# Rebalancing the state-scan readout pairs between the Vector and GpSimd engines, with new ring depths and accumulation slots

A Trainium2 kernel in raw Bass, reviewed for correctness before it was run.

## The reference

~~~python
import numpy as np
import jax
import jax.numpy as jnp
def _softmax(x, axis=-1):
    return jax.nn.softmax(x, axis=axis)
def _gelu(x):
    return jax.nn.gelu(x, approximate=True)
def _silu(x):
    return jax.nn.silu(x)
def _sigmoid(x):
    return jax.nn.sigmoid(x)
def _layernorm(x, axis=-1, eps=1e-05):
    m = jnp.mean(x, axis=axis, keepdims=True)
    v = jnp.var(x, axis=axis, keepdims=True)
    return (x - m) / jnp.sqrt(v + eps)
def _scatter_add(tgt, idx, src, axis=0):
    return tgt.at[idx].add(src)
def _segment_sum(src, seg, n):
    return jax.ops.segment_sum(src, seg, n)
kernel_name = 'mk_cond_seq_d2_seqx_r2_f2e8d7'
def setup_inputs(seed: int=0):
    np.random.seed(seed)
    _w = jnp.asarray
    def _rec_inputs():
        import jax
        import jax.numpy as jnp
        _rk = jax.random.key(seed)
        x = -0.0002928 + 1 * jax.random.normal(jax.random.fold_in(_rk, 1), (64, 128, 512), jnp.float32)
        _lenS = 128 - jax.random.randint(jax.random.fold_in(_rk, 7), (64,), 0, max(1, 128 // 4) + 1, jnp.int32)
        _lenS2 = 128 - jax.random.randint(jax.random.fold_in(_rk, 8), (64,), 0, max(1, 128 // 4) + 1, jnp.int32)
        cond_2048 = 0.0061147 + 1.02565 * jax.random.normal(jax.random.fold_in(_rk, 11), (64, 1024), jnp.float32)
        _validS = jnp.arange(128)[None, :] < _lenS[:, None]
        _validS2 = jnp.arange(128)[None, :] < _lenS2[:, None]
        _causal = jnp.tril(jnp.ones((128, 128), dtype=bool))
        mask_BxS_ik0 = jnp.where(jnp.broadcast_to(_validS[:, :], (64, 128)), 0, 1).astype(jnp.int32)
        return (x, cond_2048, mask_BxS_ik0)
    x, cond_2048, mask_BxS_ik0 = _rec_inputs()
    def _L0_cond_setup():
        import jax, jax.numpy as jnp
        import numpy as np
        D = 512
        DI = 1024
        N = 16
        DT_RANK = 64
        D_CONV = 4
        EPS = 1e-05
        def _layernorm(x, g, b):
            mu = jnp.mean(x, axis=-1, keepdims=True)
            var = jnp.mean((x - mu) ** 2, axis=-1, keepdims=True)
            return (x - mu) * jax.lax.rsqrt(var + EPS) * g + b
        def _mamba(xn, in_proj_w, conv_w, conv_b, x_proj_w, dt_proj_w, dt_proj_b, A_log, D_param, out_proj_w):
            b, sl, _ = xn.shape
            xz = jnp.einsum('bsd,ed->bse', xn, in_proj_w)
            x_in, z = jnp.split(xz, 2, axis=-1)
            xt = jnp.transpose(x_in, (0, 2, 1))
            u = jax.lax.conv_general_dilated(xt, conv_w[:, None, :], (1,), [(D_CONV - 1, 0)], feature_group_count=DI, dimension_numbers=('NCH', 'OIH', 'NCH')) + conv_b[None, :, None]
            u = jax.nn.silu(jnp.transpose(u, (0, 2, 1)))
            x_dbl = jnp.einsum('bsd,ed->bse', u, x_proj_w)
            dt_r, B, C = jnp.split(x_dbl, [DT_RANK, DT_RANK + N], axis=-1)
            dt = jax.nn.softplus(jnp.einsum('bsr,dr->bsd', dt_r, dt_proj_w) + dt_proj_b)
            A = -jnp.exp(A_log)
            def step(h, inp):
                dt_t, B_t, C_t, u_t = inp
                dA = jnp.exp(dt_t[:, :, None] * A)
                h = h * dA + (dt_t * u_t)[:, :, None] * B_t[:, None, :]
                y = jnp.einsum('bdn,bn->bd', h, C_t)
                return (h, y)
            seq = (jnp.transpose(dt, (1, 0, 2)), jnp.transpose(B, (1, 0, 2)), jnp.transpose(C, (1, 0, 2)), jnp.transpose(u, (1, 0, 2)))
            h0 = jnp.zeros((b, DI, N), xn.dtype)
            _, ys = jax.lax.scan(step, h0, seq)
            y = jnp.transpose(ys, (1, 0, 2)) + u * D_param
            y = y * jax.nn.silu(z)
            return jnp.einsum('bsd,ed->bse', y, out_proj_w)
        key = jax.random.key(seed)
        ks = jax.random.split(key, 16)
        s = lambda fan: 1.0 / np.sqrt(fan)
        inp = {'x': jax.random.normal(ks[0], (2, 1024, D), jnp.float32), 'c': jax.random.normal(ks[1], (2, 2 * D), jnp.float32), 'ln_g': jnp.ones((D,), jnp.float32), 'ln_b': jnp.zeros((D,), jnp.float32), 'ada_w': jax.random.normal(ks[2], (3 * D, 2 * D), jnp.float32) * s(2 * D), 'ada_b': jnp.zeros((3 * D,), jnp.float32), 'in_proj_w': jax.random.normal(ks[3], (2 * DI, D), jnp.float32) * s(D), 'conv_w': jax.random.normal(ks[4], (DI, D_CONV), jnp.float32) * s(D_CONV), 'conv_b': jnp.zeros((DI,), jnp.float32), 'x_proj_w': jax.random.normal(ks[5], (DT_RANK + 2 * N, DI), jnp.float32) * s(DI), 'dt_proj_w': jax.random.normal(ks[6], (DI, DT_RANK), jnp.float32) * s(DT_RANK), 'dt_proj_b': jax.random.uniform(ks[7], (DI,), jnp.float32, -4.0, -2.0), 'A_log': jnp.tile(jnp.log(jnp.arange(1, N + 1, dtype=jnp.float32)), (DI, 1)), 'D_param': jnp.ones((DI,), jnp.float32), 'out_proj_w': jax.random.normal(ks[8], (D, DI), jnp.float32) * s(DI)}
        return inp
    _L0_cond_all = _L0_cond_setup()
    _L0_cond_in = {k: v for k, v in _L0_cond_all.items() if k in ('ln_g', 'ln_b', 'ada_w', 'ada_b', 'in_proj_w', 'conv_w', 'conv_b', 'x_proj_w', 'dt_proj_w', 'dt_proj_b', 'A_log', 'D_param', 'out_proj_w')}
    del _L0_cond_all
    def _L1_cond_setup():
        import jax, jax.numpy as jnp
        import numpy as np
        H = 16
        LN_EPS = 1e-05
        def _layernorm(x, scale, bias):
            mu = jnp.mean(x, axis=-1, keepdims=True)
            var = jnp.var(x, axis=-1, keepdims=True)
            return (x - mu) * jax.lax.rsqrt(var + LN_EPS) * scale + bias
        key = jax.random.key(seed)
        ks = jax.random.split(key, 8)
        B, T, D, E = (4, 2048, 512, 1024)
        s = 0.02
        return {'x': jax.random.normal(ks[0], (B, T, D), jnp.float32), 'emb': jax.random.normal(ks[1], (B, E), jnp.float32), 'src_mask': jax.random.randint(ks[2], (B, T), 0, 2).astype(jnp.int32), 'norm_scale': jnp.ones((D,), jnp.float32), 'norm_bias': jnp.zeros((D,), jnp.float32), 'Wq': jax.random.normal(ks[3], (D, D), jnp.float32) * s, 'bq': jnp.zeros((D,), jnp.float32), 'Wk': jax.random.normal(ks[4], (D, D), jnp.float32) * s, 'bk': jnp.zeros((D,), jnp.float32), 'Wv': jax.random.normal(ks[5], (D, D), jnp.float32) * s, 'bv': jnp.zeros((D,), jnp.float32), 'film_emb_W': jax.random.normal(ks[6], (E, 2 * D), jnp.float32) * s, 'film_emb_b': jnp.zeros((2 * D,), jnp.float32), 'film_norm_scale': jnp.ones((D,), jnp.float32), 'film_norm_bias': jnp.zeros((D,), jnp.float32), 'film_out_W': jax.random.normal(ks[7], (D, D), jnp.float32) * s, 'film_out_b': jnp.zeros((D,), jnp.float32)}
    _L1_cond_all = _L1_cond_setup()
    _L1_cond_in = {k: v for k, v in _L1_cond_all.items() if k in ('norm_scale', 'norm_bias', 'Wq', 'bq', 'Wk', 'bk', 'Wv', 'bv', 'film_emb_W', 'film_emb_b', 'film_norm_scale', 'film_norm_bias', 'film_out_W', 'film_out_b')}
    del _L1_cond_all
    return {'x': x, 'cond_2048': cond_2048, 'mask_BxS_ik0': mask_BxS_ik0, 'L0_cond_ln_g': _L0_cond_in['ln_g'], 'L0_cond_ln_b': _L0_cond_in['ln_b'], 'L0_cond_ada_w': _L0_cond_in['ada_w'], 'L0_cond_ada_b': _L0_cond_in['ada_b'], 'L0_cond_in_proj_w': _L0_cond_in['in_proj_w'], 'L0_cond_conv_w': _L0_cond_in['conv_w'], 'L0_cond_conv_b': _L0_cond_in['conv_b'], 'L0_cond_x_proj_w': _L0_cond_in['x_proj_w'], 'L0_cond_dt_proj_w': _L0_cond_in['dt_proj_w'], 'L0_cond_dt_proj_b': _L0_cond_in['dt_proj_b'], 'L0_cond_A_log': _L0_cond_in['A_log'], 'L0_cond_D_param': _L0_cond_in['D_param'], 'L0_cond_out_proj_w': _L0_cond_in['out_proj_w'], 'L1_cond_norm_scale': _L1_cond_in['norm_scale'], 'L1_cond_norm_bias': _L1_cond_in['norm_bias'], 'L1_cond_Wq': _L1_cond_in['Wq'], 'L1_cond_bq': _L1_cond_in['bq'], 'L1_cond_Wk': _L1_cond_in['Wk'], 'L1_cond_bk': _L1_cond_in['bk'], 'L1_cond_Wv': _L1_cond_in['Wv'], 'L1_cond_bv': _L1_cond_in['bv'], 'L1_cond_film_emb_W': _L1_cond_in['film_emb_W'], 'L1_cond_film_emb_b': _L1_cond_in['film_emb_b'], 'L1_cond_film_norm_scale': _L1_cond_in['film_norm_scale'], 'L1_cond_film_norm_bias': _L1_cond_in['film_norm_bias'], 'L1_cond_film_out_W': _L1_cond_in['film_out_W'], 'L1_cond_film_out_b': _L1_cond_in['film_out_b']}
def reference(x, cond_2048, mask_BxS_ik0, L0_cond_ln_g, L0_cond_ln_b, L0_cond_ada_w, L0_cond_ada_b, L0_cond_in_proj_w, L0_cond_conv_w, L0_cond_conv_b, L0_cond_x_proj_w, L0_cond_dt_proj_w, L0_cond_dt_proj_b, L0_cond_A_log, L0_cond_D_param, L0_cond_out_proj_w, L1_cond_norm_scale, L1_cond_norm_bias, L1_cond_Wq, L1_cond_bq, L1_cond_Wk, L1_cond_bk, L1_cond_Wv, L1_cond_bv, L1_cond_film_emb_W, L1_cond_film_emb_b, L1_cond_film_norm_scale, L1_cond_film_norm_bias, L1_cond_film_out_W, L1_cond_film_out_b):
    import jax
    import jax.numpy as jnp
    def _L0_cond_ref(x, c, ln_g, ln_b, ada_w, ada_b, in_proj_w, conv_w, conv_b, x_proj_w, dt_proj_w, dt_proj_b, A_log, D_param, out_proj_w):
        import jax, jax.numpy as jnp
        import numpy as np
        D = 512
        DI = 1024
        N = 16
        DT_RANK = 64
        D_CONV = 4
        EPS = 1e-05
        def _layernorm(x, g, b):
            mu = jnp.mean(x, axis=-1, keepdims=True)
            var = jnp.mean((x - mu) ** 2, axis=-1, keepdims=True)
            return (x - mu) * jax.lax.rsqrt(var + EPS) * g + b
        def _mamba(xn, in_proj_w, conv_w, conv_b, x_proj_w, dt_proj_w, dt_proj_b, A_log, D_param, out_proj_w):
            b, sl, _ = xn.shape
            xz = jnp.einsum('bsd,ed->bse', xn, in_proj_w)
            x_in, z = jnp.split(xz, 2, axis=-1)
            xt = jnp.transpose(x_in, (0, 2, 1))
            u = jax.lax.conv_general_dilated(xt, conv_w[:, None, :], (1,), [(D_CONV - 1, 0)], feature_group_count=DI, dimension_numbers=('NCH', 'OIH', 'NCH')) + conv_b[None, :, None]
            u = jax.nn.silu(jnp.transpose(u, (0, 2, 1)))
            x_dbl = jnp.einsum('bsd,ed->bse', u, x_proj_w)
            dt_r, B, C = jnp.split(x_dbl, [DT_RANK, DT_RANK + N], axis=-1)
            dt = jax.nn.softplus(jnp.einsum('bsr,dr->bsd', dt_r, dt_proj_w) + dt_proj_b)
            A = -jnp.exp(A_log)
            def step(h, inp):
                dt_t, B_t, C_t, u_t = inp
                dA = jnp.exp(dt_t[:, :, None] * A)
                h = h * dA + (dt_t * u_t)[:, :, None] * B_t[:, None, :]
                y = jnp.einsum('bdn,bn->bd', h, C_t)
                return (h, y)
            seq = (jnp.transpose(dt, (1, 0, 2)), jnp.transpose(B, (1, 0, 2)), jnp.transpose(C, (1, 0, 2)), jnp.transpose(u, (1, 0, 2)))
            h0 = jnp.zeros((b, DI, N), xn.dtype)
            _, ys = jax.lax.scan(step, h0, seq)
            y = jnp.transpose(ys, (1, 0, 2)) + u * D_param
            y = y * jax.nn.silu(z)
            return jnp.einsum('bsd,ed->bse', y, out_proj_w)
        ada = jnp.einsum('bc,ec->be', jax.nn.silu(c), ada_w) + ada_b
        shift, scale, gate = jnp.split(ada, 3, axis=1)
        xn = _layernorm(x, ln_g, ln_b)
        xn = xn * (1.0 + scale[:, None, :]) + shift[:, None, :]
        x_ssm = _mamba(xn, in_proj_w, conv_w, conv_b, x_proj_w, dt_proj_w, dt_proj_b, A_log, D_param, out_proj_w)
        return x + gate[:, None, :] * x_ssm
    def _L1_cond_ref(x, emb, src_mask, norm_scale, norm_bias, Wq, bq, Wk, bk, Wv, bv, film_emb_W, film_emb_b, film_norm_scale, film_norm_bias, film_out_W, film_out_b):
        import jax, jax.numpy as jnp
        import numpy as np
        H = 16
        LN_EPS = 1e-05
        def _layernorm(x, scale, bias):
            mu = jnp.mean(x, axis=-1, keepdims=True)
            var = jnp.var(x, axis=-1, keepdims=True)
            return (x - mu) * jax.lax.rsqrt(var + LN_EPS) * scale + bias
        B, T, D = x.shape
        dh = D // H
        xn = _layernorm(x, norm_scale, norm_bias)
        q = xn @ Wq + bq
        k = xn @ Wk + bk
        v = xn @ Wv + bv
        mask = (src_mask == 1)[:, :, None]
        k = jnp.where(mask, -jnp.inf, k)
        v = jnp.where(mask, 0.0, v)
        q = q.reshape(B, T, H, dh).transpose(0, 2, 1, 3)
        k = k.reshape(B, T, H, dh).transpose(0, 2, 1, 3)
        v = v.reshape(B, T, H, dh).transpose(0, 2, 1, 3)
        q = jax.nn.softmax(q, axis=-1)
        k = jax.nn.softmax(k, axis=2)
        attn = jnp.einsum('bhse,bhsd->bhed', k, v)
        y = jnp.einsum('bhtd,bhed->bhte', q, attn)
        y = y.transpose(0, 2, 1, 3).reshape(B, T, D)
        emb_out = jax.nn.silu(emb) @ film_emb_W + film_emb_b
        scale, shift = jnp.split(emb_out, 2, axis=-1)
        h = _layernorm(y, film_norm_scale, film_norm_bias) * (1.0 + scale[:, None, :]) + shift[:, None, :]
        h = jax.nn.silu(h) @ film_out_W + film_out_b
        return x + h
    x = _L0_cond_ref(x, cond_2048, L0_cond_ln_g, L0_cond_ln_b, L0_cond_ada_w, L0_cond_ada_b, L0_cond_in_proj_w, L0_cond_conv_w, L0_cond_conv_b, L0_cond_x_proj_w, L0_cond_dt_proj_w, L0_cond_dt_proj_b, L0_cond_A_log, L0_cond_D_param, L0_cond_out_proj_w)
    x = _L1_cond_ref(x, cond_2048, mask_BxS_ik0, L1_cond_norm_scale, L1_cond_norm_bias, L1_cond_Wq, L1_cond_bq, L1_cond_Wk, L1_cond_bk, L1_cond_Wv, L1_cond_bv, L1_cond_film_emb_W, L1_cond_film_emb_b, L1_cond_film_norm_scale, L1_cond_film_norm_bias, L1_cond_film_out_W, L1_cond_film_out_b)
    return x
_drawn_inputs = setup_inputs
def setup_inputs(seed=0):
    import zlib
    import numpy as np
    out = dict(_drawn_inputs(seed))
    spreads = {'L0_cond_ln_g': (1.0, 0.2),
     'L0_cond_ln_b': (0.0, 0.1),
     'L0_cond_ada_b': (0.0, 0.1),
     'L0_cond_conv_b': (0.0, 0.1),
     'L0_cond_D_param': (1.0, 0.2),
     'L1_cond_norm_scale': (1.0, 0.2),
     'L1_cond_norm_bias': (0.0, 0.1),
     'L1_cond_bq': (0.0, 0.372),
     'L1_cond_bk': (0.0, 0.8),
     'L1_cond_bv': (0.0, 0.1),
     'L1_cond_film_emb_b': (0.0, 0.1),
     'L1_cond_film_norm_scale': (1.0, 0.2),
     'L1_cond_film_norm_bias': (0.0, 0.296),
     'L1_cond_film_out_b': (0.0, 0.1)}
    factors = {}
    for name, (base, spread) in spreads.items():
        noise = np.random.default_rng([zlib.crc32(name.encode()), seed]).standard_normal(out[name].shape)
        drawn = base * np.exp(spread * noise) if base else spread * noise
        out[name] = jnp.asarray(drawn.astype(out[name].dtype))
    for name, factor in factors.items():
        out[name] = (out[name] * factor).astype(out[name].dtype)
    return out
~~~

## The kernel before

This version passed the check below.

Parts that the change does not touch are left out, as marked.

~~~python
from contextlib import ExitStack
import concourse.bass as bass
from concourse import mybir
F32 = mybir.dt.float32
I32 = mybir.dt.int32
ALU = mybir.AluOpType
ACT = mybir.ActivationFunctionType
AX = mybir.AxisListType
P = 128
D = 512
DI = 1024
NST = 16
RANK = 64
TAPS = 4
COND = 1024
HD = 32
EPS = 1e-5
KD = D // P
KI = DI // P
GB = 2
GT = GB * P
UNITS = NST * 4
XD = RANK + 2 * NST
def wait(eng, sem, value):
    if isinstance(value, int) and value <= 0:
        return
    eng.wait_ge(sem, value)
def sp_wait(sp, sem, value):
    wait(sp, sem, value)
    sp.nop(nofuse=True)
KINDS = "GDGDDGDD"
D_PAIRS = [p for p, kind in enumerate(KINDS) if kind == "D"]
G_PAIRS = [p for p, kind in enumerate(KINDS) if kind == "G"]
ND, NGP = len(D_PAIRS), len(G_PAIRS)
D_ACC = [6, 10, 11, 15, 17]
G_ACC = [7, 12, 17]
G_LAG = 3
SIDE = [
    ("Z", 0, 0, [0, 0, 2, 2]),
    ("DT", 1, 0, [2]),
    ("Z", 1, 0, [3, 4, 5, 5]),
    ("XI", 2, 1, [7, 8, 8, 9]),
    ("O", 0, -1, [9, 10, 12, 13, 13, 14, 14, 15]),
    ("CV", 1, 1, [16, 16, 18, 18]),
    ("DT", 2, 0, [18]),
    ("XI", 3, 1, [19, 20, 20, 21]),
    ("O", 1, -1, [24, 24, 25, 25, 26, 27, 28, 29]),
    ("CV", 2, 1, [29, 30, 30, 32]),
    ("DT", 3, 0, [33]),
    ("CV", 3, 1, [33, 34, 34, 35]),
    ("Z", 2, 0, [37, 37, 39, 40]),
    ("Z", 3, 0, [40, 41, 41, 42]),
    ("XP", 0, 1, [44, 45, 45, 46]),
    ("XN", 0, 2, [48]),
    ("XN", 1, 2, [48]),
    ("DT", 0, 1, [50]),
    ("XI", 0, 2, [51, 52, 52, 53]),
    ("XI", 1, 2, [55, 56, 56, 57]),
    ("CV", 0, 2, [57, 58, 59, 60]),
]
BANKS = 3
SIGS = ("Z", "CV", "DT")
PARTS = {"Z": 4, "O": 8, "XI": 4, "CV": 4, "XP": 4, "DT": 1, "XN": 1}
Z_BLOCK = [(0, 0), (1, 0), (0, 1), (1, 1)]
A_AFTER = {"Z": 2, "CV": 2, "DT": 2, "XN": 2, "XI": 2, "XP": 2}
DT_COPY = 6
D_AFTER = {"Z": 4, "CV": 4, "DT": 4, "O": 2}
G_AFTER = {"O": 4}
YZ_AT = [18, 34, 50, 66]
YT_AT = [20, 36, 52, 68]
YF_AT = [22, 38, 54, 70]
DMM_AT = [6, 22, 38, 54]
Q_STATS, Q_AGGR, Q_RSTD, Q_NMR, Q_XHAT = 34, 35, 38, 40, 42
B_RING = 4
A_RING = 4
C_RING = 4
PAIRS = UNITS // 2
FAR = 1e30
def mamba(nc, ctx, NG, W, C, io):
    def sb(name, shape, dt=F32):
        return ctx.enter_context(nc.sbuf_tensor(name, shape, dt))
    def sem(name):
        return ctx.enter_context(nc.semaphore(name))
    x_in = sb("x_in", [P, GB, D])
    stats = sb("stats", [P, GB, 6])
    mv = sb("mv", [P, GB, 2])
    lnv = sb("lnv", [P, GB])
    rstd = sb("rstd", [P, GB])
    nmr = sb("nmr", [P, GB])
    xnF = [sb(f"xnF{i}", [P, KD, GT]) for i in range(2)]
    xin = [sb(f"xin{i}", [P, 2, GB, TAPS - 1 + P]) for i in range(2)]
    u = [sb(f"u{i}", [P, KI, GT]) for i in range(2)]
    tmp = [sb(f"tmp{i}", [P, D]) for i in range(2)]
    xd = sb("xd", [XD + 1, GT])
    dt = [sb(f"dt{i}", [P, 2, GT]) for i in range(2)]
    du = [sb(f"du{i}", [P, 2, GT]) for i in range(2)]
    bc = sb("bc", [P, 2, NST, GT])
    dbu = [sb(f"dbu{i}", [P, 2, 2, GT]) for i in range(B_RING)]
    hS = [sb(f"hS{i}", [P, 2, 2, GT]) for i in range(2)]
    hC = [sb(f"hC{i}", [P, 2, 2, GT]) for i in range(C_RING)]
    zs = sb("zs", [P, GB, D])
    yz = sb("yz", [P, GB, 2 * P])
    yzF = [[sb(f"yzF{j}{i}", [P, 2, GB, P]) for i in range(2 if j < 2 else 1)] for j in range(4)]
    gb = sb("gb", [P, D])
    xres = sb("xres", [P, D])
    bank = [ctx.enter_context(nc.psum_tensor(f"side{i}", [P, 512], F32)) for i in range(BANKS)]
    dA = ctx.enter_context(nc.psum_tensor("dA", [P, A_RING, 2, GT], F32))
    Y = ctx.enter_context(nc.psum_tensor("Y", [P, GB, 2 * P], F32))
    x_loaded, xres_loaded, gate_loaded, x1_stored, b_stored = (
        sem(n) for n in ("x_loaded", "xres_loaded", "gate_loaded", "x1_stored", "b_stored"))
    b_loaded = [sem(f"b_loaded{k}") for k in range(4)]
    c_loaded = [sem(f"c_loaded{k}") for k in range(4)]
    init_done, dA_ready, dbu_ready, scan_done, hcD_done, hcP_done, yD_done, yP_done = (
        sem(n) for n in ("init_done", "dA_ready", "dbu_ready", "scan_done", "hcD_done", "hcP_done", "yD_done", "yP_done"))
    bn_done, stats_done, lnv_done, rstd_done, neg_done, nmr_done, xhat_done = (
        sem(n) for n in ("bn_done", "stats_done", "lnv_done", "rstd_done", "neg_done", "nmr_done", "xhat_done"))
    filled = {k: sem("filled_" + k) for k in PARTS}
    xn_done, xin_done, u_done, xd_done, dt_done, zs_done, og_done = (
        sem(n) for n in ("xn_done", "xin_done", "u_done", "xd_done", "dt_done", "zs_done", "og_done"))
    step0, step1, sig_done = ({k: sem(f"{s}_{k}") for k in SIGS} for s in ("step0", "step1", "sig"))
    du_done, dtc_done, dmm_done, yz_done, yt_done, yzf_done, x1_done = (
        sem(n) for n in ("du_done", "dtc_done", "dmm_done", "yz_done", "yt_done", "yzf_done", "x1_done"))
    PER_GROUP = {"Z": 4, "XN": 2, "XI": 4, "CV": 4, "XP": 1, "DT": 4, "O": 2}
    EMPTIED = {"Z": zs_done, "XN": xn_done, "XI": xin_done, "CV": u_done, "XP": xd_done, "DT": dtc_done, "O": og_done}
    def nth(kind, j, g):
        return g * PER_GROUP[kind] + (j + 1)
    def inside(at, d):
        return 0 <= at + d < NG
    def side_at(at):
        return [(kind, j, d, slots) for kind, j, d, slots in SIDE if inside(at, d)]
    def sigs_at(at):
        return [(kind, j, d) for kind, j, d, _ in side_at(at) if kind in SIGS]
    FIRST = -2
    side_base = {at: sum(len(side_at(i)) for i in range(FIRST, at)) for at in range(FIRST, NG + 1)}
    sig_base = {at: sum(len(sigs_at(i)) for i in range(FIRST, at)) for at in range(FIRST, NG + 1)}
    def earlier(back, c, at, g, listed):
        own = listed(at)
        i, a = c - back, at
        while i < 0:
            a -= 1
            if a < FIRST:
                return None
            i += len(listed(a))
        kind, j, d = listed(a)[i][:3]
        return kind, j, g + (d + a - at)
    def bank_freed(eng, g, q):
        old, go = (q - A_RING, g) if q >= A_RING else (q - A_RING + UNITS, g - 1)
        j, p = old // NST, old % NST // 2
        if KINDS[p] == "D":
            wait(eng, hcD_done, go * 4 * ND + (j * ND + D_PAIRS.index(p) + 1))
        else:
            wait(eng, scan_done, go * UNITS + (old + 1))
    def over_groups(eng, body):
        for at in (-2, -1, 0):
            body(at, at)
        with eng.Fori(0, (NG - 4) // 2) as i:
            body(i * 2 + 1, 1)
            body(i * 2 + 2, 2)
        for at in range(NG - 3, NG + 1):
            body(at, at)
    block = ctx.enter_context(nc.Block())
    @block.sync
    def _(sp):
        def load_b(sp, g, k):
            sp_wait(sp, dbu_ready, g * PAIRS - 8 + 2 * (k + 1))
            sp.dma_start(bc[:, 0, 4 * k:4 * k + 4, :], io["b"][4 * k:4 * k + 4, :].partition_broadcast(P)).then_inc(b_loaded[k], 16)
        def load_c(sp, g, k):
            sp_wait(sp, hcD_done, g * 4 * ND - ND + sum(i <= 2 * k + 1 for i in D_PAIRS))
            sp_wait(sp, hcP_done, g * 4 * NGP - NGP + sum(i <= 2 * k + 1 for i in G_PAIRS))
            sp.dma_start(bc[:, 1, 4 * k:4 * k + 4, :],
                         io["b"][NST + 4 * k:NST + 4 * k + 4, :].partition_broadcast(P)).then_inc(c_loaded[k], 16)
        def residual(sp, gq, b):
            n = gq * GB + b
            sp_wait(sp, x1_done, n)
            sp.dma_start(gb[:, :], io["gate"][bass.ds(n, 1), :].rearrange("b d -> (b d)").partition_broadcast(P)).then_inc(gate_loaded, 16)
            sp_wait(sp, x1_stored, n * 16)
            sp.dma_start(xres[:, :], io["x"][bass.ds(n, 1), :, :].rearrange("b t d -> (b t) d")).then_inc(xres_loaded, 16)
        def keep(sp, gq, b):
            n = gq * GB + b
            sp_wait(sp, x1_done, n + 1)
            sp.dma_start(io["x1"][bass.ds(n, 1), :, :].rearrange("b t d -> (b t) d"), xres[:, :]).then_inc(x1_stored, 16)
        def body(g, at):
            ge, gp, gq = g + 2, g + 1, g - 1
            if inside(at, 2):
                sp_wait(sp, filled["XN"], ge * 2)
                sp.dma_start(x_in[:, :, :], io["x"][bass.ds(ge * GB, GB), :, :].rearrange("b t d -> t b d")).then_inc(x_loaded, 16)
            if inside(at, 0):
                load_c(sp, g, 3)
            if inside(at, -1):
                for b in range(GB):
                    residual(sp, gq, b)
                    keep(sp, gq, b)
            if inside(at, 1):
                sp_wait(sp, xd_done, gp + 1)
                for k in range(4):
                    sp_wait(sp, b_loaded[k], 16 * gp)
                    sp_wait(sp, c_loaded[k], 16 * gp)
                sp.dma_start(io["b"], xd[RANK:XD, :]).then_inc(b_stored, 16)
                sp_wait(sp, b_stored, 16 * gp + 16)
                load_b(sp, gp, 0)
                load_b(sp, gp, 1)
                load_c(sp, gp, 0)
                load_b(sp, gp, 2)
                load_c(sp, gp, 1)
                load_b(sp, gp, 3)
                load_c(sp, gp, 2)
        over_groups(sp, body)
        sp.wait_ge(x1_stored, 16 * NG * GB)
    @block.tensor
    def _(pe):
        def accumulate(src):
            for n in range(2):
                for k in range(2):
                    for b in range(GB):
                        last = pe.matmul(Y[:, b, k * P:(k + 1) * P], src[:, n, k, b * P:(b + 1) * P], C["ident"][:, :],
                                         start=False, stop=False, is_transpose=True, skip_group_check=True)
            return last
        def vector_pair(g, j, m):
            i = j * ND + m
            wait(pe, hcD_done, g * 4 * ND + (i + 1))
            accumulate(hC[i % C_RING]).then_inc(yD_done, 1)
        def gpsimd_pair(g, j, m):
            i = j * NGP + m
            wait(pe, hcP_done, g * 4 * NGP + (i + 1))
            accumulate(hS[i % 2]).then_inc(yP_done, 1)
        def skip_term(g, j, par):
            wait(pe, yzf_done, g * 4 + j)
            wait(pe, u_done, g * 4 + (j + 1))
            for b in range(GB):
                for k in range(2):
                    last = pe.matmul(Y[:, b, k * P:(k + 1) * P], u[par][:, 2 * j + k, b * P:(b + 1) * P],
                                     W["skip"][:, 2 * j + k, :], start=(b == 0 and k == 0), stop=False, skip_group_check=True)
            last.then_inc(dmm_done, 1)
        def turn_y(g, j):
            wait(pe, yz_done, g * 4 + (j + 1))
            out = Y[:, :, :].rearrange("p b c -> p (b c)")
            for k in range(2):
                for b in range(GB):
                    s = (k * GB + b) * P
                    last = pe.transpose(out[:, s:s + P], yz[:, b, k * P:(k + 1) * P], C["ident"][:, :])
            last.then_inc(yt_done, 1)
        def piece(kind, j, out, part, own, par):
            half, two = part // 2, (2 * (part % 2), 2 * (part % 2) + 1)
            if kind == "Z":
                b, hf = Z_BLOCK[j]
                last = pe.matmul(out[:, :], xnF[par][:, part, b * P:(b + 1) * P],
                                 W["in"][:, part, DI + hf * D:DI + (hf + 1) * D], start=(part == 0), stop=(part == KD - 1))
            elif kind == "O":
                if part == 0:
                    wait(pe, yzf_done, own * 4 + 4)
                last = pe.matmul(out[:, :], yzF[part // 2][par if part < 4 else 0][:, part % 2, j, :], W["out"][:, part, :], start=(part == 0), stop=(part == KI - 1))
            elif kind == "XN":
                wait(pe, xhat_done, own * GB + GB)
                for e in range(2):
                    for b in range(GB):
                        s, k = (e * GB + b) * P, 2 * j + e
                        last = pe.transpose(out[:, s:s + P], x_in[:, b, k * P:(k + 1) * P], C["ident"][:, :])
            elif kind == "XI":
                if part == 0:
                    wait(pe, xn_done, own * 2 + 2)
                e = 2 * j + half
                for k in two:
                    last = pe.matmul(out[:, half * GT:(half + 1) * GT], W["in"][:, k, e * P:(e + 1) * P],
                                     xnF[par][:, k, :], start=(k == 0), stop=(k == KD - 1))
            elif kind == "CV":
                if part == 0:
                    wait(pe, xin_done, own * 4 + (j + 1))
                e = 2 * j + half
                for t in two:
                    last = pe.matmul(out[:, half * GT:(half + 1) * GT].rearrange("p (b t) -> p b t", b=GB),
                                     W["conv"][:, e, t, :], xin[j % 2][:, half, :, t:t + P], start=(t == 0), stop=(t == TAPS - 1))
            elif kind == "XP":
                if part == 0:
                    wait(pe, u_done, own * 4 + 4)
                for k in (2 * part, 2 * part + 1):
                    last = pe.matmul(out[0:XD, 0:GT], W["x"][:, k, 0:XD], u[par][:, k, :], start=(k == 0), stop=(k == KI - 1))
            elif kind == "DT":
                wait(pe, xd_done, own + 1)
                for i in range(2):
                    e = 2 * j + i
                    last = pe.matmul(out[:, i * GT:(i + 1) * GT], W["dt"][:, e * P:(e + 1) * P], xd[:, :], start=True, stop=True)
            if part == PARTS[kind] - 1:
                last.then_inc(filled[kind], 1)
        def body(g, at):
            side = side_at(at)
            for q in range(UNITS):
                for j in range(4):
                    t = YT_AT[j]
                    if q == t % UNITS and inside(at, -(t // UNITS)):
                        turn_y(g - t // UNITS, j)
                for j in range(4):
                    if q == DMM_AT[j] and inside(at, 0):
                        skip_term(g, j, at % 2)
                for j in range(4):
                    for m in range(ND):
                        t = 16 * j + D_ACC[m]
                        if q == t % UNITS and inside(at, -(t // UNITS)):
                            vector_pair(g - t // UNITS, j, m)
                    for m in range(NGP):
                        t = 16 * j + G_ACC[m]
                        if q == t % UNITS and inside(at, -(t // UNITS)):
                            gpsimd_pair(g - t // UNITS, j, m)
                for c, (kind, j, d, slots) in enumerate(side):
                    for part in range(PARTS[kind]):
                        if q == slots[part]:
                            if part == 0:
                                old = earlier(BANKS, c, at, g, side_at)
                                if old:
                                    wait(pe, EMPTIED[old[0]], nth(*old))
                            piece(kind, j, bank[(side_base[at] + c) % BANKS], part, g + d, (at + d) % 2)
        pe.wait_ge(init_done, 6)
        over_groups(pe, body)
    @block.scalar
    def _(act):
        act.preload_act_table_set("natural_log_exp_and_others")
        act.wait_ge(init_done, 6)
        def decay(g, q, e):
            j, n = q // NST, q % NST
            last = act.activation(dA[:, q % A_RING, e, :], dt[j % 2][:, e, :], ACT.Exp, scale=C["A"][:, 2 * j + e, n:n + 1])
            if e == 1:
                last.then_inc(dA_ready, 1)
        def simple(kind, j, src, own, par):
            wait(act, filled[kind], nth(kind, j, own))
            if kind == "XN":
                wait(act, filled["Z"], own * 4 - 4)
                for part in range(2):
# ... lines 327 to 396 left out
                stages(q, 1, 1)
                stages(q, 0, 0)
                for (kind, j, d, end, bk, s, off), of, go in side:
                    if kind == "DT" and q == end + DT_COPY - off:
                        copy_dt(j, bank[bk], go + d)
                    if kind in ("XN", "XI", "XP") and q == end + A_AFTER[kind] - off:
                        simple(kind, j, bank[bk], go + d, (of + d) % 2)
                for j in range(4):
                    t = YF_AT[j]
                    if q == t % UNITS and inside(at, -(t // UNITS)):
                        take_y(g - t // UNITS, j, (at - t // UNITS) % 2)
                if inside(at, 2) and q == Q_RSTD:
                    wait(act, stats_done, g + 3)
                    act.activation(lnv[:, :], mv[:, :, 1], ACT.Ln, bias=C["eps"][:, 0:1]).then_inc(lnv_done, 1)
                    wait(act, lnv_done, g + 3)
                    act.activation(rstd[:, :], lnv[:, :], ACT.Exp, scale=-0.5).then_inc(rstd_done, 1)
                if inside(at, 2) and q == Q_NMR:
                    wait(act, rstd_done, g + 3)
                    act.activation(mv[:, :, 0], mv[:, :, 0], ACT.Copy, scale=-1.0).then_inc(neg_done, 1)
                    wait(act, neg_done, g + 3)
                    for b in range(GB):
                        last = act.activation(nmr[:, b:b + 1], mv[:, b, 0:1], ACT.Copy, scale=rstd[:, b:b + 1])
                    last.then_inc(nmr_done, 1)
                if inside(at, 2) and q == Q_XHAT:
                    wait(act, nmr_done, g + 3)
                    for b in range(GB):
                        act.activation(x_in[:, b, :], x_in[:, b, :], ACT.Identity, scale=rstd[:, b:b + 1],
                                       bias=nmr[:, b:b + 1]).then_inc(xhat_done, 1)
        over_groups(act, body)
    @block.vector
    def _(dve):
        for i in range(2):
            dve.memset(dt[i][:, :, :].rearrange("p e (b t) -> p (e b) t", b=GB)[:, :, 0:1], FAR).then_inc(init_done, 1)
            dve.memset(xin[i][:, :, :, 0:TAPS - 1], 0.0).then_inc(init_done, 1)
        dve.memset(xd[XD:XD + 1, :], 1.0).then_inc(init_done, 1)
        dve.memset(W["dt"][RANK:XD, :], 0.0).then_inc(init_done, 1)
        dve.wait_ge(init_done, 6)
        def readout(g, j, m):
            p, i = D_PAIRS[m], j * ND + m
            n, k = 2 * p, 2 * p % A_RING
            wait(dve, scan_done, g * UNITS + (16 * j + n + 2))
            if j == 0:
                wait(dve, c_loaded[p // 2], 16 * g + 16)
            wait(dve, yD_done, g * 4 * ND + (i - C_RING + 1))
            dve.tensor_tensor(hC[i % C_RING][:, :, :, :], dA[:, k:k + 2, :, :],
                              bc[:, 1, n:n + 2, :].unsqueeze(2).broadcast_to([P, 2, 2, GT]), ALU.mult).then_inc(hcD_done, 1)
        def gate_y(g, j):
            wait(dve, yP_done, g * 4 * NGP + NGP * (j + 1))
            wait(dve, yD_done, g * 4 * ND + ND * (j + 1))
            wait(dve, zs_done, g * 4 + 2 * (j // 2 + 1))
            wait(dve, yt_done, g * 4 + j)
            s = (j % 2) * 2 * P
            dve.tensor_tensor(yz[:, :, :], Y[:, :, :], zs[:, :, s:s + 2 * P], ALU.mult).then_inc(yz_done, 1)
        def side_dve(kind, j, src, t, own, par):
            if kind in SIGS:
                wait(dve, sig_done[kind], nth(kind, j, own))
            else:
                wait(dve, filled[kind], nth(kind, j, own))
            if kind == "Z":
                b, hf = Z_BLOCK[j]
                wait(dve, yz_done, own * 4 + 2 * hf)
                dve.tensor_tensor(zs[:, b, :], src[:, :], t[:, :], ALU.mult).then_inc(zs_done, 1)
            elif kind == "O":
                wait(dve, gate_loaded, own * 32 + 16 * (j + 1))
                dve.tensor_tensor(gb[:, :], src[:, :], gb[:, :], ALU.mult).then_inc(og_done, 1)
            elif kind == "CV":
                wait(dve, dmm_done, own * 4 - 8 + (j + 1))
                wait(dve, filled["XP"], own - 1)
                for e in range(2):
                    last = dve.scalar_tensor_tensor(u[par][:, 2 * j + e, :], src[:, e * GT:(e + 1) * GT],
                                                    C["cb"][:, 2 * j + e:2 * j + e + 1], t[:, e * GT:(e + 1) * GT],
                                                    ALU.add, ALU.mult)
                last.then_inc(u_done, 1)
            elif kind == "DT":
                dve.scalar_tensor_tensor(src[:, :], src[:, :], 0.0, t[:, :], ALU.max, ALU.add).then_inc(dt_done, 1)
                wait(dve, dt_done, own * 4 + (j + 1))
                wait(dve, dbu_ready, own * PAIRS + 8 * (j - 1))
                dve.tensor_tensor(du[j % 2][:, :, :].rearrange("p e t -> p (e t)"), src[:, :],
                                  u[par][:, 2 * j:2 * j + 2, :].rearrange("p e t -> p (e t)"), ALU.mult).then_inc(du_done, 1)
        def work(at, off):
            side, s = [], 0
            for c, (kind, j, d, slots) in enumerate(side_at(at)):
                side.append((kind, j, d, slots[-1], (side_base[at] + c) % BANKS, s if kind in SIGS else 0, off))
                s += kind in SIGS
            return side
        def body(g, at):
            late = [(e, at - 1, g - 1) for e in (work(at - 1, UNITS) if at > FIRST else [])]
            side = late + [(e, at, g) for e in work(at, 0)]
            for q in range(UNITS):
                j, n = q // NST, q % NST
                if inside(at, 2) and q == Q_AGGR:
                    wait(dve, bn_done, g * GB + 3 * GB)
                if inside(at, 0):
                    wait(dve, dA_ready, g * UNITS + (q + 1))
                    wait(dve, dbu_ready, g * PAIRS + (q // 2 + 1))
                    p, half = n // 2, n % 2
                    if KINDS[p] == "D":
                        out = dA[:, q % A_RING, :, :]
                    else:
                        i = j * NGP + G_PAIRS.index(p)
                        if half == 0:
                            wait(dve, yP_done, g * 4 * NGP + (i - 1))
                        out = hS[i % 2][:, half, :, :]
                    dve.tensor_tensor_scan(out.rearrange("p e t -> p (e t)"), dA[:, q % A_RING, :, :].rearrange("p e t -> p (e t)"),
                                           dbu[(q // 2) % B_RING][:, q % 2, :, :].rearrange("p e t -> p (e t)"),
                                           0.0, ALU.mult, ALU.add).then_inc(scan_done, 1)
                    if KINDS[p] == "D" and half == 1:
                        readout(g, j, D_PAIRS.index(p))
                for j in range(4):
                    t = YZ_AT[j]
                    if q == t % UNITS and inside(at, -(t // UNITS)):
                        gate_y(g - t // UNITS, j)
                if inside(at, 2) and q == Q_STATS:
                    wait(dve, x_loaded, g * 16 + 48)
                    for b in range(GB):
                        dve.bn_stats(stats[:, b, :], x_in[:, b, :]).then_inc(bn_done, 1)
                if inside(at, 2) and q == Q_AGGR:
                    for b in range(GB):
                        last = dve.bn_aggr(mv[:, b, :], stats[:, b, :])
                    last.then_inc(stats_done, 1)
                for (kind, j, d, end, bk, s, off), of, go in side:
                    if kind in D_AFTER and q == end + D_AFTER[kind] - off:
                        side_dve(kind, j, bank[bk], tmp[(sig_base[of] + s) % 2], go + d, (of + d) % 2)
        over_groups(dve, body)
    @block.gpsimd
    def _(gps):
        def scale_b(g, p):
            j, n = p // 8, 2 * (p % 8)
            wait(gps, scan_done, g * UNITS + 2 * (p - B_RING + 1))
            if p < 8 and p % 2 == 0:
                wait(gps, b_loaded[p // 2], 16 * g + 16)
            if p % 8 == 0:
                wait(gps, du_done, g * 4 + (j + 1))
            gps.tensor_tensor(dbu[p % B_RING][:, :, :, :], du[j % 2][:, :, :].unsqueeze(1).broadcast_to([P, 2, 2, GT]),
                              bc[:, 0, n:n + 2, :].unsqueeze(2).broadcast_to([P, 2, 2, GT]), ALU.mult).then_inc(dbu_ready, 1)
        def readout(g, j, m):
            p, i = G_PAIRS[m], j * NGP + m
            n = 2 * p
            wait(gps, scan_done, g * UNITS + (16 * j + n + 2))
            if j == 0:
                wait(gps, c_loaded[p // 2], 16 * g + 16)
            h = hS[i % 2][:, :, :, :]
            gps.tensor_tensor(h, h, bc[:, 1, n:n + 2, :].unsqueeze(2).broadcast_to([P, 2, 2, GT]), ALU.mult).then_inc(hcP_done, 1)
        def body(g, at):
            for p in range(PAIRS):
                if inside(at, 0):
                    scale_b(g, p)
                for j in range(4):
                    for m in range(NGP):
                        t = 8 * j + G_PAIRS[m] + G_LAG
                        if p == t % PAIRS and inside(at, -(t // PAIRS)):
                            readout(g - t // PAIRS, j, m)
                for kind, j, d, slots in SIDE:
                    if kind == "O" and (slots[-1] + G_AFTER[kind]) // 2 + 2 == p and inside(at, d):
                        n = (g + d) * GB + j
                        wait(gps, og_done, n + 1)
                        wait(gps, xres_loaded, n * 16 + 16)
                        gps.tensor_tensor(xres[:, :], xres[:, :], gb[:, :], ALU.add).then_inc(x1_done, 1)
        over_groups(gps, body)
def attention(nc, ctx, NG, C, io):
    def sb(name, shape, dt=F32):
        return ctx.enter_context(nc.sbuf_tensor("p3_" + name, shape, dt))
    def sem(name):
        return ctx.enter_context(nc.semaphore(name))
    MASKED = -3.0e38
    NH = D // HD
    wk, wv, wq, wo = (sb(n, [P, KD, D]) for n in ("wk", "wv", "wq", "wo"))
    bv, bq, bo = (sb(n, [P, D]) for n in ("bv_all", "bq_all", "bo_all"))
    cols = sb("ncols", [P, 3, KD])
    heads = sb("heads", [P, P])
    x_in = sb("x1_in", [P, GB, D])
    stats = sb("stats1", [P, GB, 6])
    mv = sb("mv1", [P, GB, 2])
    rstd = sb("rstd1", [P, 2, GB])
    xhat = sb("xhat1", [P, GB, D])
    xnF = sb("xnF1", [P, KD, GT])
    mask_i = sb("mask_i", [P, GT], I32)
    mask_f = sb("mask_f", [P, GT])
    k_e = sb("k_e", [P, KD, GT])
    kmax = sb("kmax", [P, KD, GB])
    ksum = sb("ksum", [P, KD, GB])
    v = sb("v", [P, GB, D])
    q = sb("q", [P, GB, D])
    qmax = sb("qmax", [P, GB, NH])
    qsum = sb("qsum", [P, GB, NH])
    kT = sb("kT", [P, GB, D])
    qF = sb("qF", [P, GB, KD, P])
    at = sb("at", [P, GB, KD, P])
    y = sb("y", [P, GB, D])
    yst = sb("yst", [P, GB, 6])
    ymv = sb("ymv", [P, GB, 2])
    yr = sb("yr", [P, 2, GB])
    yhat = sb("yhat", [P, GB, D])
    hp = sb("hp", [P, GB, D])
    ht = sb("ht", [P, GB, D])
    hF = sb("hF", [P, GB, D])
    xr = sb("xr", [P, GB, D])
    banks = [[ctx.enter_context(nc.psum_tensor(f"pair{i}{b}", [P, 512], F32)) for b in range(2)] for i in range(4)]
    names = ("w_in x_loaded mask_loaded xr_loaded out_stored "
             "bn_a st_a lnv_a rstd_a ln1_done xn_done mask_done k_emptied kmax_r kneg_done e_done rk_done es_done v_done "
             "q_emptied qmax_done qsub_done qe_done qsum_r rq_done kT_done qF_done at_done y_emptied bn_b st_b lnv_b rstd_b "
             "yhat_done hp_done h_step hsig_done hF_done xb_done f_done").split()
    s = {n: sem("p3_" + n) for n in names}
    f = {n: sem("p3_filled_" + n) for n in ("XN", "K", "V", "Q", "ET", "QT", "AT", "Y", "HT", "F")}
    def over_groups(eng, body):
        def peeled(g):
            body(g, g + 2 < NG, 0 <= g + 1 < NG, 0 <= g < NG, 0 <= g - 1)
        for g in range(-2, 2):
            peeled(g)
        with eng.Fori(0, NG - 4) as i:
            body(i + 2, True, True, True, True)
        for g in range(NG - 2, NG + 1):
            peeled(g)
    block = ctx.enter_context(nc.Block())
    @block.sync
    def _(sp):
        def load_weights():
            for w, name in ((wk, "Wk"), (wv, "Wv"), (wq, "Wq"), (wo, "Wo")):
                sp.dma_start(w[:, :, :], io[name].rearrange("(k p) n -> p k n", p=P)).then_inc(s["w_in"], 16)
            for t, name in ((bv, "bv"), (bq, "bq"), (bo, "bo")):
                sp.dma_start(t[:, :], io[name].partition_broadcast(P)).then_inc(s["w_in"], 16)
            for n, name in enumerate(("n_g", "n_b", "bk")):
                sp.dma_start(cols[:, n, :], io[name]).then_inc(s["w_in"], 16)
            sp.dma_start(heads[:, :], io["heads"]).then_inc(s["w_in"], 16)
        def body(g, S, A, B, Cc):
            sg, a, c = g + 2, g + 1, g - 1
            if S:
                sp_wait(sp, s["ln1_done"], sg * GB)
                sp.dma_start(x_in[:, :, :], io["x1"][bass.ds(sg * GB, GB), :, :].rearrange("b t d -> t b d")).then_inc(s["x_loaded"], 16)
            if isinstance(g, int) and g == -2:
                load_weights()
            if A:
                sp_wait(sp, s["mask_done"], a)
                sp.dma_start(mask_i[:, :].rearrange("p (b t) -> p b t", b=GB),
                             io["mask"][bass.ds(a * GB, GB), :].partition_broadcast(P)).then_inc(s["mask_loaded"], 16)
            if Cc:
                sp_wait(sp, s["out_stored"], c * 16)
                sp.dma_start(xr[:, :, :], io["x1"][bass.ds(c * GB, GB), :, :].rearrange("b t d -> t b d")).then_inc(s["xr_loaded"], 16)
                sp_wait(sp, s["f_done"], c * GB + GB)
                sp.dma_start(io["out"][bass.ds(c * GB, GB), :, :].rearrange("b t d -> t b d"), xr[:, :, :]).then_inc(s["out_stored"], 16)
        over_groups(sp, body)
        sp.wait_ge(s["out_stored"], 16 * NG)
    @block.tensor
# ... lines 640 to 925 left out
def setup(nc, ctx, NB, W, C, io):
    def sb(name, shape, dt=F32):
        return ctx.enter_context(nc.sbuf_tensor(name, shape, dt))
    def sem(name):
        return ctx.enter_context(nc.semaphore(name))
    KC = COND // P
# ... lines 932 to 941 left out
    ps = [ctx.enter_context(nc.psum_tensor(f"mod{i}", [P, 512], F32)) for i in range(8)]
# ... lines 943 to 948 left out
    LN_G, LN_B, SHIFT, SCALE, F_SCALE, F_SHIFT, F_G, F_B = range(8)
# ... lines 950 to 1041 left out
def program(nc, io, NB):
    NG = NB // GB
    with ExitStack() as all_parts:
        def const(stack, where, name, shape):
            where[name] = stack.enter_context(nc.sbuf_tensor("c_" + name, shape, F32))
        C, W = {}, {}
# ... lines 1048 to 1090 left out
def kernel(**inputs):
# ... lines 1092 to 1097 left out
    NB = arrays["in_x"].shape[0]
    io = {k[3:]: nc.dram_tensor(k, v.shape, _mybir.dt.from_np(v.dtype), kind="ExternalInput").ap() for k, v in arrays.items()}
    io["gate"] = nc.dram_tensor("gate_scratch", (NB, D), F32, kind="Internal").ap()
    io["b"] = nc.dram_tensor("b_scratch", (2 * NST, GT), F32, kind="Internal").ap()
    io["x1"] = nc.dram_tensor("x1_scratch", (NB, P, D), F32, kind="Internal").ap()
    io["out"] = nc.dram_tensor("out_0", (NB, P, D), F32, kind="ExternalOutput").ap()
# ... lines 1104 to 1107 left out
~~~

## The change

The change evens out the work of multiplying the scanned states by C in the mamba phase. Four of the eight state pairs per block now go to GpSimd and four stay on the Vector engine, where the split was three and five. The GpSimd staging buffers `hS` become a ring of three so that more readouts can be in flight, and the Vector ring `hC` shrinks to three so that SBUF use stays the same. The PE accumulation slots are moved to match the new order of pairs.

~~~diff
--- before.py
+++ after.py
@@ -27,14 +27,14 @@
     eng.wait_ge(sem, value)
 def sp_wait(sp, sem, value):
     wait(sp, sem, value)
     sp.nop(nofuse=True)
-KINDS = "GDGDDGDD"
+KINDS = "GGDGDGDD"
 D_PAIRS = [p for p, kind in enumerate(KINDS) if kind == "D"]
 G_PAIRS = [p for p, kind in enumerate(KINDS) if kind == "G"]
 ND, NGP = len(D_PAIRS), len(G_PAIRS)
-D_ACC = [6, 10, 11, 15, 17]
-G_ACC = [7, 12, 17]
+D_ACC = [8, 11, 15, 17]
+G_ACC = [7, 10, 14, 17]
 G_LAG = 3
 SIDE = [
     ("Z", 0, 0, [0, 0, 2, 2]),
     ("DT", 1, 0, [2]),
@@ -72,9 +72,10 @@
 DMM_AT = [6, 22, 38, 54]
 Q_STATS, Q_AGGR, Q_RSTD, Q_NMR, Q_XHAT = 34, 35, 38, 40, 42
 B_RING = 4
 A_RING = 4
-C_RING = 4
+C_RING = 3
+S_RING = 3
 PAIRS = UNITS // 2
 FAR = 1e30
 def mamba(nc, ctx, NG, W, C, io):
     def sb(name, shape, dt=F32):
@@ -95,9 +96,9 @@
     dt = [sb(f"dt{i}", [P, 2, GT]) for i in range(2)]
     du = [sb(f"du{i}", [P, 2, GT]) for i in range(2)]
     bc = sb("bc", [P, 2, NST, GT])
     dbu = [sb(f"dbu{i}", [P, 2, 2, GT]) for i in range(B_RING)]
-    hS = [sb(f"hS{i}", [P, 2, 2, GT]) for i in range(2)]
+    hS = [sb(f"hS{i}", [P, 2, 2, GT]) for i in range(S_RING)]
     hC = [sb(f"hC{i}", [P, 2, 2, GT]) for i in range(C_RING)]
     zs = sb("zs", [P, GB, D])
     yz = sb("yz", [P, GB, 2 * P])
     yzF = [[sb(f"yzF{j}{i}", [P, 2, GB, P]) for i in range(2 if j < 2 else 1)] for j in range(4)]
@@ -221,9 +222,9 @@
             accumulate(hC[i % C_RING]).then_inc(yD_done, 1)
         def gpsimd_pair(g, j, m):
             i = j * NGP + m
             wait(pe, hcP_done, g * 4 * NGP + (i + 1))
-            accumulate(hS[i % 2]).then_inc(yP_done, 1)
+            accumulate(hS[i % S_RING]).then_inc(yP_done, 1)
         def skip_term(g, j, par):
             wait(pe, yzf_done, g * 4 + j)
             wait(pe, u_done, g * 4 + (j + 1))
             for b in range(GB):
@@ -494,10 +495,10 @@
                         out = dA[:, q % A_RING, :, :]
                     else:
                         i = j * NGP + G_PAIRS.index(p)
                         if half == 0:
-                            wait(dve, yP_done, g * 4 * NGP + (i - 1))
-                        out = hS[i % 2][:, half, :, :]
+                            wait(dve, yP_done, g * 4 * NGP + (i - S_RING + 1))
+                        out = hS[i % S_RING][:, half, :, :]
                     dve.tensor_tensor_scan(out.rearrange("p e t -> p (e t)"), dA[:, q % A_RING, :, :].rearrange("p e t -> p (e t)"),
                                            dbu[(q // 2) % B_RING][:, q % 2, :, :].rearrange("p e t -> p (e t)"),
                                            0.0, ALU.mult, ALU.add).then_inc(scan_done, 1)
                     if KINDS[p] == "D" and half == 1:
@@ -534,9 +535,9 @@
             n = 2 * p
             wait(gps, scan_done, g * UNITS + (16 * j + n + 2))
             if j == 0:
                 wait(gps, c_loaded[p // 2], 16 * g + 16)
-            h = hS[i % 2][:, :, :, :]
+            h = hS[i % S_RING][:, :, :, :]
             gps.tensor_tensor(h, h, bc[:, 1, n:n + 2, :].unsqueeze(2).broadcast_to([P, 2, 2, GT]), ALU.mult).then_inc(hcP_done, 1)
         def body(g, at):
             for p in range(PAIRS):
                 if inside(at, 0):
~~~

## The check

The check is the build for the chip, then a run in the instruction-level simulator with its race detector on. The run must end, and the outputs must be finite and agree with the reference within bounds. The ways it can end:

A. it passes
B. a data race: two accesses to the same memory (SBUF, PSUM or DRAM) that nothing orders, a PSUM bank conflict among them
C. a semaphore race: a wait that different increments can meet, or an increment or clear that is not ordered with a wait and can change what the wait sees
D. deadlock or hang: instructions wait on each other for ever, whether the build finds the cycle, the simulator stops, or the run times out
E. NaN or inf turns up in an output or on the way
F. wrong values: finite, but they differ from the reference by more than the check allows
G. a read of memory that was never written or still holds another tile's data, or an access out of bounds
H. the build refuses the kernel: no space, an operand or instruction that the hardware rules do not allow, or a check of the builder such as low-precision accumulation
I. the chip stops the program with an error

## The review, before the run

**Derived constants.** `KINDS = "GGDGDGDD"` gives `D_PAIRS = [2,4,6,7]` and `G_PAIRS = [0,1,3,5]`, so `ND = NGP = 4`. That is 16 pairs of each kind per group, where it was 20 and 12.

**Least trusted: `hS` across a group boundary.** The slot is `hS[i % S_RING]`, with `i = j * NGP + ...` restarting at 0 in each group. The guard is `wait(dve, yP_done, g * 4 * NGP + (i - S_RING + 1))`. It assumes that the slot's previous user lies exactly three pairs back in the global count. That holds over a boundary only if pairs per group is a multiple of the ring depth.
- Before: 12 % 2 = 0, and 20 % 4 = 0 for `hC`.
- Now: 16 % 3 = 1 for both rings.

In numbers, the last pair of group g is i = 15 (j = 3, pair 5), in slot 15 % 3 = 0. The first pair of group g+1 is i = 0, also slot 0. Its guard asks for `yP_done >= 16(g+1) - 2`, which covers accumulations only through i = 13. Reusing the slot safely needs 16(g+1).

Could anything else order them?
- GpSimd's readout of i = 15 has t = 24 + 5 + 3 = 32, so it runs at p = 0 of the next body, after `scale_b(g+1, 0)`.
- The Vector scan at q = 0 waits for `dbu_ready`, which that `scale_b` raises before the readout.
- It also waits for `dA_ready`; the visible `bank_freed` guard rests on `scan_done` and `hcD_done`, never on `hcP_done`.
- PE accumulates i = 15 at 48 + 17 = 65, which is q = 1 of the next body.
- The first Vector wait for the full count is in `gate_y`, at `YZ_AT` 66, so q = 2. By then the scans at q = 0 and 1 have written both halves of `hS[0]`.

So the scans write `hS[0]` while GpSimd multiplies it in place and PE transposes it, with no wait between them. Group 1 is the first to do this.

**`hC` across the boundary.** It has the same mismatch: i = 15 and the next i = 0 share slot 0, and the guard asks for only 16(g+1) - 2. The first D readout of a group is pair 2, at q = 5. It follows `gate_y` for j = 3 at q = 2 on the same engine, which waits for `yD_done` up to 16(g+1). Safe.

**Rings inside a group.** Pair i reuses the slot of i - 3, and the guard i - 2 is exact.

**Deadlock.** The tightest `hS` wait is pair 5 at q = 16j+10 on PE slot 16j+7, the same as before. Pair 3 at 16j+6 needs slot 16j+1. The `hC` readout of pair 7 at 16j+15 needs slot 16j+8. PE slots trail their producers: vector slots 8, 11, 15, 17 against scans ending at 5, 9, 13, 15. No cycle found.

**Y accumulation.** `skip_term` at 6 opens the group, the first pair is at 7, the last at 17, and the gate is at 18. The gate's counts scale with `NGP` and `ND`. Safe.

**dA ring.** `bank_freed` derives from `KINDS` and `D_PAIRS`. G halves are freed by `scan_done`, D pairs by `hcD_done`. Safe.

**C loads.** `load_c` counts pairs with `i <= 2*k+1` in both lists. k = 0 needs only GpSimd pairs 0 and 1; k = 3 needs all D pairs. Each engine waits on `c_loaded[p // 2]` for every quarter it uses at j = 0. Safe.

**Space and operands.** One `hS` buffer is added and one `hC` buffer removed, each 4 KiB per partition, so SBUF is unchanged. Shapes and dtypes are unchanged.

**Numerics.** Without the overlap only the summation order changes. With it, the last G pair of one group and the first of the next can corrupt each other, but the race detector should object first.

A 2%, B 92%, C 1%, D 2%, E 0.5%, F 2%, G 0.3%, H 0.1%, I 0.1%.

Forecast: B

## The result

The version failed with a data race.

~~~text
RaceCondition: Single-core race (core 0)
WRITE(hS0) without proper synchronization with prior op WRITE(hS0) which is Pool instruction #55, but this WRITE is only synchronized with Pool instructions through #54.
Prior Instruction I-9189 :  PL TensorTensor wait:S[scan_done]>=R[Pool_tmp_9186] out=[dt.float32@hS0_set:[[1024, 128], [1, 1024]]] in=[dt.float32@hS0_set:[[1024, 128], [1, 1024]], dt.float32@bc_set+6656:[[8192, 128], [256, 2], [0, 2], [1, 256]]] op=AluOpType.mult  update:S[hcP_done]++1
Current Instruction I-6816 : DVE TensorScalarPtr wait:S[yP_done]>=R[DVE_tmp_6813] out=[dt.float32@hS0_set:[[1024, 128], [1, 512]]] in=[dt.float32@dA_set:[[2048, 128], [1, 512]], 0, dt.float32@dbu0_set:[[1024, 128], [1, 512]]] op0=AluOpType.mult reverse0=False op1=AluOpType.add reverse1=False apply_transpose=False is_tensor_scalar_addr=False is_scalar_tensor_tensor=True is_tensor_tensor_scan=True negate_second_output=False  update:S[scan_done]++1
~~~

## The repair

A later version passed the same check. Against the failing version:

~~~diff
--- before.py
+++ after.py
@@ -22,18 +22,22 @@
 UNITS = NST * 4
 XD = RANK + 2 * NST
 def wait(eng, sem, value):
     if isinstance(value, int) and value <= 0:
         return
     eng.wait_ge(sem, value)
 def sp_wait(sp, sem, value):
     wait(sp, sem, value)
     sp.nop(nofuse=True)
+def slot_free(i, ring, n):
+    if i >= ring:
+        return i - ring + 1
+    return max(k for k in range(n) if k % ring == i) + 1 - n
 KINDS = "GGDGDGDD"
 D_PAIRS = [p for p, kind in enumerate(KINDS) if kind == "D"]
 G_PAIRS = [p for p, kind in enumerate(KINDS) if kind == "G"]
 ND, NGP = len(D_PAIRS), len(G_PAIRS)
 D_ACC = [8, 11, 15, 17]
 G_ACC = [7, 10, 14, 17]
 G_LAG = 3
 SIDE = [
     ("Z", 0, 0, [0, 0, 2, 2]),
@@ -432,19 +436,19 @@
         dve.memset(xd[XD:XD + 1, :], 1.0).then_inc(init_done, 1)
         dve.memset(W["dt"][RANK:XD, :], 0.0).then_inc(init_done, 1)
         dve.wait_ge(init_done, 6)
         def readout(g, j, m):
             p, i = D_PAIRS[m], j * ND + m
             n, k = 2 * p, 2 * p % A_RING
             wait(dve, scan_done, g * UNITS + (16 * j + n + 2))
             if j == 0:
                 wait(dve, c_loaded[p // 2], 16 * g + 16)
-            wait(dve, yD_done, g * 4 * ND + (i - C_RING + 1))
+            wait(dve, yD_done, g * 4 * ND + slot_free(i, C_RING, 4 * ND))
             dve.tensor_tensor(hC[i % C_RING][:, :, :, :], dA[:, k:k + 2, :, :],
                               bc[:, 1, n:n + 2, :].unsqueeze(2).broadcast_to([P, 2, 2, GT]), ALU.mult).then_inc(hcD_done, 1)
         def gate_y(g, j):
             wait(dve, yP_done, g * 4 * NGP + NGP * (j + 1))
             wait(dve, yD_done, g * 4 * ND + ND * (j + 1))
             wait(dve, zs_done, g * 4 + 2 * (j // 2 + 1))
             wait(dve, yt_done, g * 4 + j)
             s = (j % 2) * 2 * P
             dve.tensor_tensor(yz[:, :, :], Y[:, :, :], zs[:, :, s:s + 2 * P], ALU.mult).then_inc(yz_done, 1)
@@ -490,19 +494,19 @@
                 if inside(at, 0):
                     wait(dve, dA_ready, g * UNITS + (q + 1))
                     wait(dve, dbu_ready, g * PAIRS + (q // 2 + 1))
                     p, half = n // 2, n % 2
                     if KINDS[p] == "D":
                         out = dA[:, q % A_RING, :, :]
                     else:
                         i = j * NGP + G_PAIRS.index(p)
                         if half == 0:
-                            wait(dve, yP_done, g * 4 * NGP + (i - S_RING + 1))
+                            wait(dve, yP_done, g * 4 * NGP + slot_free(i, S_RING, 4 * NGP))
                         out = hS[i % S_RING][:, half, :, :]
                     dve.tensor_tensor_scan(out.rearrange("p e t -> p (e t)"), dA[:, q % A_RING, :, :].rearrange("p e t -> p (e t)"),
                                            dbu[(q // 2) % B_RING][:, q % 2, :, :].rearrange("p e t -> p (e t)"),
                                            0.0, ALU.mult, ALU.add).then_inc(scan_done, 1)
                     if KINDS[p] == "D" and half == 1:
                         readout(g, j, D_PAIRS.index(p))
                 for j in range(4):
                     t = YZ_AT[j]
                     if q == t % UNITS and inside(at, -(t // UNITS)):
~~~

## Which parts matter

Each of these was run through the same check:

- only the part of the repair at lines 31 to 31 (from `KINDS = "GGDGDGDD"`) of the failing version: failed with a data race, as before
- the repair without its part at lines 441 to 441 (from `wait(dve, yD_done, g * 4 * ND + (i - C_RING + 1))`) of the failing version: passed the check
- the repair without its part at lines 499 to 499 (from `wait(dve, yP_done, g * 4 * NGP + (i - S_RING + 1))`) of the failing version: failed with a data race, as before

## Why

The fault is the guard on the `hS` ring at a group boundary. The change sets `S_RING = 3`, and `KINDS = "GGDGDGDD"` gives `NGP = 4`, so each group has 16 G pairs. The index `i = j * NGP + G_PAIRS.index(p)` restarts at 0 in each group, and so does the slot `hS[i % S_RING]`.

The guard `wait(dve, yP_done, g * 4 * NGP + (i - S_RING + 1))` assumes that the slot's last user lies three pairs back. That fails across the boundary because 16 % 3 = 1. The old code had 12 pairs on two slots, and 12 % 2 = 0 kept the same formula exact.

The three boundary cases are:
- i = 0 uses slot 0. Its last user is i = 15 of the group before, so the wait must reach 16g. The code asks for 16g - 2.
- i = 1 uses slot 1, last used by i = 13. It needs 16g - 2, and the code asks for 16g - 1.
- i = 2 uses slot 2, last used by i = 14. It needs 16g - 1, and the code asks for 16g.

Only i = 0 is too weak. The other two ask for more than they need.

The message identifies this pair.
- **Prior instruction.** It reads `bc_set+6656`. The C half of `bc` starts at 16 × 256 = 4096, and the remaining 2560 is 10 × 256. So n = 10, which is pair 5. Pair 5 has i = 4j + 3, and slot 0 leaves i = 3 or i = 15.
- **Current instruction.** It is a scan that waits on `yP_done`, so `half == 0`. It reads `dbu0` and the start of `dA`, which leaves i = 0 (q = 0) or i = 12 (q = 48).
- **The pair.** Within a group, i = 12 waits for a count that covers i = 9 and so also i = 3. What remains is the readout of i = 15 against the scan of i = 0 in the next group.

The off-by-one in the message, #54 against #55, fits the GpSimd body. At p = 0 it issues `scale_b(g, p)` and then the readout with t = 24 + 5 + 3 = 32. The scan at q = 0 waits for `dbu_ready`, which that `scale_b` raises, and nothing makes it wait for the instruction after it. That #54 is this `scale_b` is inferred from the code order; the message does not name it.

The first Vector wait for the full `yP_done` count is in `gate_y`, at `YZ_AT` 66. That is q = 2 of the next body, after both halves of `hS[0]` have been rewritten. PE's accumulation of i = 15 from `hS[0]` is, by the code, unordered with the scan in the same way, but the message does not name it.

The repair's line at 499 removes the fault. `slot_free(0, 3, 16)` is 15 + 1 - 16 = 0, so the scan waits until every G pair of the previous group has been accumulated. PE accumulates i = 15 only after `hcP_done`, so this one wait orders both the GpSimd write and the PE read. It is a cure, since it adds the missing order and hides nothing from the check. It also makes i = 1 and i = 2 exact, which is looser than before and still sufficient.

The runs agree. The helper alone fails as before, because nothing calls it. The repair without line 499 fails with a data race. The repair without line 441 passes.

Line 441 concerns `hC`, which has the same arithmetic mismatch. The first D readout of a group is at q = 5, after `gate_y` at q = 2 on the same engine has waited for the full `yD_done` count. Line 441 therefore makes the formula right but is not needed with this schedule.

A ring depth that divides 16 would make the old formula exact again (not run; the SBUF space and the schedule would have to be checked). What the extra wait costs in time was not shown.

## On a chip

It can do harm on a chip: the Trainium skill's big-picture page says that the engines run in parallel and synchronise only through semaphores, and that unsynchronised access to the same memory is a real hazard. By the code, the Vector scan can overwrite `hS[0]` while GpSimd still multiplies it and before PE adds it to `Y`, which would give wrong sums and no error. No chip run was shown.

## The review in hindsight

The review forecast B and named the exact pair of accesses. The deciding step was "It assumes that the slot's previous user lies exactly three pairs back in the global count", followed by 16 % 3 = 1 and the numbers for i = 15 and i = 0.

It then looked for any other ordering: `dbu_ready`, `dA_ready`, and the first full wait in `gate_y` at q = 2. The observation that `scale_b` raises `dbu_ready` "before the readout" matches the single-instruction gap between #54 and #55 in the message.

Its separate verdict on `hC`, safe because `gate_y` precedes the first D readout, was confirmed by the run that left out line 441. It worked only i = 0 at the boundary. The guards for i = 1 and i = 2 come out over-strict, so the conclusion stands.

## What to carry to other kernels

When a ring's depth or the number of uses per trip changes, check that the uses per trip are a multiple of the depth wherever the slot index restarts each trip. If they are not, "current index minus depth" no longer names the slot's last user over the boundary, so work out the needed count for each index below the ring depth. Then check whether an earlier wait on the same engine already covers a weak guard: here it did for `hC` and did not for `hS`, though both had the same formula.
